# A change to a kernel

A Trainium2 kernel in raw Bass. Each change is traced through the code before it is run; then its result is given, and at the end why.

## The inputs

The reference program's inputs, by name, type and shape:

~~~text
x: float32 [6250, 512]
src: int32 [100000]
dst: int32 [100000]
L0_gnn_t_emb: float32 [256]
L0_gnn_W: float32 [512, 512]
L0_gnn_b: float32 [512]
L0_gnn_Wt: float32 [256, 512]
L0_gnn_bt: float32 [512]
L1_gnn_Wl1: float32 [512, 512]
L1_gnn_Wr1: float32 [512, 512]
L1_gnn_b1: float32 [512]
L1_gnn_Wl2: float32 [512, 512]
L1_gnn_Wr2: float32 [512, 512]
L1_gnn_b2: float32 [512]
~~~

## The kernel

This version passes the check below. Parts that the changes do not touch are left out, as marked.

~~~python
import concourse.bass as bass
from concourse import mybir
from contextlib import ExitStack
def gnn_resnorm(nc, x, src, dst, t_emb, w0, b0, wt, bt, wl1t, wr1t, b1, wl2t, wr2t, b2, out):
    fp32, f32r, bf16 = mybir.dt.float32, mybir.dt.float32r, mybir.dt.bfloat16
    i32, u16 = mybir.dt.int32, mybir.dt.uint16
    ALU, ACT, AX = mybir.AluOpType, mybir.ActivationFunctionType, mybir.AxisListType
    N, D = x.shape
    E = src.shape[0]
    P = 128
    T = -(-N // P)
    TAIL = N - (T - 1) * P
    KD = D // P
    KE = t_emb.shape[0] // P
    EPS = 1e-5
    CH = 2
    GROUP = CH * P
    NG = -(-E // GROUP)
    SLOTS = 8
    HR = 4
    NS = -(-(NG + T - 1) // SLOTS) * SLOTS
    NW = NS // HR
    SB = -(-NS // P)
    PR = 4
    LEAD = 3
    DEV_LAG = PR + 1
    NORM_LAG = DEV_LAG + 1
    STORE_LAG = DEV_LAG + NORM_LAG + 1
    WPAD = 2
    ROOT_RATE = T / (0.55 * NS / HR)
    SKIP = 65535.0
    NL = 3
    EC = -(-E // P)
    HB = 34
    EPAD = (NG + 1) * GROUP
    NB, BT = 7, T // 7
    assert EC % HB == 0 and NB * BT == T and NS % SLOTS == 0 and SLOTS % HR == 0 and HB % 2 == 0
    ctx = ExitStack()
    with ctx:
        def sb(name, shape, dt, scope=ctx):
            return scope.enter_context(nc.sbuf_tensor(name, shape, dt))
        def pb(name, shape, dt):
            return ctx.enter_context(nc.psum_tensor(name, shape, dt))
        def sem(name):
            return ctx.enter_context(nc.semaphore(name))
        src_rows = nc.dram_tensor("src_rows", [NG + 1, GROUP], i32, kind="Internal").ap()
        dst_rows = nc.dram_tensor("dst_rows", [NG + 1, GROUP], i32, kind="Internal").ap()
        tables = [nc.dram_tensor(f"table{n}", [(T + 2) * P, D], fp32, kind="Internal").ap() for n in range(NL)]
        X = sb("X", [P, T, D], fp32)
        idx_tab = sb("idx_tab", [P, CH, SB * P], u16)
        loc_tab = sb("loc_tab", [P, CH, SB * P], bf16)
        flags = sb("flags", [1, SB * P], i32)
        ended = sb("ended", [1, WPAD + P], i32)
        rooted = sb("rooted", [1, WPAD + P], i32)
        brow = sb("brow", [P, D], fp32)
        ones = sb("ones", [P, P], fp32)
        ident = sb("ident", [P, P], fp32)
        iota_row = sb("iota_row", [P, P], bf16)
        zeros = sb("zeros", [P, P], bf16)
        dinv = sb("dinv", [P, T], fp32)
        rcnt = sb("rcnt", [P, T], fp32)
        sums = sb("sums", [P, T], fp32)
        root = sb("root", [P, T], fp32)
        sqsum = sb("sqsum", [P, T], fp32)
        eps = sb("eps", [P, 1], fp32)
        idx_ring = sb("idx_ring", [P, 2, CH, SLOTS], i32)
        early = ExitStack()
        dst_nat = sb("dst_nat", [P, EC], i32, early)
        dst_hi_i = sb("dst_hi_i", [P, EC], i32, early)
        dst_lo_i = sb("dst_lo_i", [P, EC], i32, early)
        dst_hi = sb("dst_hi", [P, EC], bf16, early)
        dst_lo = sb("dst_lo", [P, EC], bf16, early)
        iota_lo = sb("iota_lo", [P, P, HB], bf16, early)
        oh_lo = sb("oh_lo", [P, 2 * P * HB], bf16, early)
        oh_hi = sb("oh_hi", [P, 2 * T * HB], bf16, early)
        hpad = sb("hpad", [1, EPAD - E], i32, early)
        early.close()
        mid = ExitStack()
        stage = sb("stage", [P, 2, BT, D], fp32, mid)
        srow = sb("srow", [P, SB, GROUP], i32, mid)
        drow = sb("drow", [P, SB, GROUP], i32, mid)
        locf = sb("locf", [P, SB, GROUP], fp32, mid)
        idxf = sb("idxf", [P, SB, GROUP], fp32, mid)
        off_lo = sb("off_lo", [P, SB, GROUP], fp32, mid)
        late_wt = sb("late_wt", [P, KE, D], fp32, mid)
# ... lines 86 to 88 left out
        end_t = sb("end_t", [P, T], fp32, mid)
        grp_f = sb("grp_f", [P, 2, T], fp32, mid)
        grp_i = sb("grp_i", [P, 2, T], i32, mid)
        grp_s = sb("grp_s", [P, 2, T], i32, mid)
        steps_t = sb("steps_t", [P, T], fp32, mid)
        send_t = sb("send_t", [P, T], fp32, mid)
        shift_t = sb("shift_t", [P, T], fp32, mid)
        iota_t = sb("iota_t", [P, T + 1], fp32, mid)
# ... lines 97 to 100 left out
        grp_sf = sb("grp_sf", [P, SB], fp32, mid)
        grp_si = sb("grp_si", [P, SB], i32, mid)
        flag_s = sb("flag_s", [P, SB], fp32, mid)
        next_s = sb("next_s", [P, SB], fp32, mid)
        ended_w = sb("ended_w", [P, 1], fp32, mid)
        rooted_w = sb("rooted_w", [P, 2], fp32, mid)
        win_end = sb("win_end", [P, 1], fp32, mid)
        mid.close()
        hi = sb("hi", [P, SLOTS, CH, D], f32r)
        oh = sb("oh", [P, SLOTS, CH, P], f32r)
        W = sb("W", [P, 2, KD, D], fp32)
        selfbuf = sb("selfbuf", [P, D], fp32)
        agg = sb("agg", [P, D], fp32)
        selfT = sb("selfT", [P, D], fp32)
        aggT = sb("aggT", [P, D], fp32)
        hbuf = sb("hbuf", [P, D], fp32)
        raw = sb("raw", [P, SLOTS, CH, D], fp32)
        sum_ps = pb("sum_ps", [P, D], fp32)
        aggT_ps = pb("aggT_ps", [P, D], fp32)
        selfT_ps = pb("selfT_ps", [P, D], fp32)
        prod_ps = pb("prod_ps", [P, PR * D], fp32)
        root_ps = pb("root_ps", [P, D], fp32)
        hist_ps = root_ps
        tmp_ps = [prod_ps[:, n * D:(n + 1) * D] for n in range(3)]
        names = """edges_copied pad_made dst_loaded x_loaded consts_made oh_ready oh_used hist_done deg_made
            total_ps sched_ready rows_gathered tabs_ps tabs_read tabs_made loads_done bias_ps bias_made
            staged stage_stored0 stage_stored1 zero_stored w_loaded chain lo_ready zeroed gathered hi_ready
            pe_done self_loaded sum_ready agg_ready aggT_done aggT_ready prod_ready prod_read
            selfT_done selfT_ready root_ready root_added root_taken
            mean_ready squares_made rstd_ready norm_ready x_stored h_stored h_ready x_reloaded idx_copied
            out_stored flags_ps slot_claimed x_tail_zero""".split()
        S = {n: sem(n) for n in names}
        slot_full = [sem(f"slot_full{n}") for n in range(SLOTS)]
        block = ctx.enter_context(nc.Block())
        X2 = X[:, :, :].rearrange("p t d -> p (t d)")
        lo = raw[:, :, :, :].bitcast(f32r)
        def tile_of_x(t1):
            return X2[:, bass.ds(t1 * D - D, D)]
        def column(per_node, t1):
            return per_node[:, bass.ds(t1 - 1, 1)]
        def product(t1):
            return prod_ps[:, bass.ds((t1 % PR) * D, D)]
        def by_end_of(eng, row, w):
            return eng.value_load(row[0:1, bass.ds(w + WPAD, 1)], min_val=0, max_val=T + 1)
        def lagged(t1, lag):
            return nc.s_assert_within(t1 - lag, 1, T, skip_runtime_bounds_check_because="the first tiles are left out")
        def each(eng, first, end, part, most=T):
            with eng.If(end > first):
                with eng.Fori(first, end) as t:
                    part(nc.s_assert_within(t + 1, 1, most, skip_runtime_bounds_check_because="a tile of the graph"))
                eng.nop()
        @block.sync
        def _(sp):
            full = E // GROUP * GROUP
            for rows, edges in ((src_rows, src), (dst_rows, dst)):
                flat = rows.rearrange("g e -> (g e)")
                sp.dma_start(flat[0:full].rearrange("(g e) -> g e", e=GROUP),
                             edges[0:full].rearrange("(g e) -> g e", e=GROUP)).then_inc(S["edges_copied"], 16)
                sp.dma_start(flat[full:E].rearrange("(a e) -> a e", a=1),
                             edges[full:E].rearrange("(a e) -> a e", a=1)).then_inc(S["edges_copied"], 16)
                if rows is src_rows:
                    sp.wait_ge(S["pad_made"], 1)
                sp.dma_start(flat[E:EPAD].rearrange("(a e) -> a e", a=1),
                             hpad[0:1, 0:EPAD - E]).then_inc(S["edges_copied"], 16)
            sp.wait_ge(S["edges_copied"], 6 * 16)
            flat = dst_rows.rearrange("g e -> (g e)")
            sp.dma_start(dst_nat[:, :], flat[0:P * EC].rearrange("(p c) -> p c", p=P)).then_inc(S["dst_loaded"], 16)
            sp.wait_ge(S["x_tail_zero"], 1)
            sp.dma_start(X[0:TAIL, T - 1, :], x[(T - 1) * P:N, :]).then_inc(S["x_loaded"], 16)
            for a in range(0, T - 1, 8):
                sp.dma_start(X[:, a:a + 8, :],
                             x[a * P:(a + 8) * P, :].rearrange("(t p) d -> p t d", p=P)).then_inc(S["x_loaded"], 16)
            sp.wait_ge(S["hist_done"], 1)
            for p0, row in ((0, b0), (1, bt)):
                sp.dma_start(brow[p0:p0 + 1, :], row.rearrange("(a d) -> a d", a=1)).then_inc(S["loads_done"], 16)
            for k in range(KE):
                sp.dma_start(tcol[:, k:k + 1],
                             t_emb[k * P:(k + 1) * P].rearrange("(p a) -> p a", a=1)).then_inc(S["loads_done"], 16)
            sp.dma_start(late_wt[:, :, :], wt.rearrange("(k p) d -> p k d", p=P)).then_inc(S["loads_done"], 16)
            for L in range(NL):
                if L == 0:
                    sp.wait_ge(S["tabs_made"], 1)
                    sp.wait_ge(S["bias_made"], 1)
                    sp.wait_ge(S["stage_stored0"], 16 * 4)
                    sp.wait_ge(S["stage_stored1"], 16 * 3)
                    sp.dma_start(W[:, 0, :, :], w0.rearrange("(k p) d -> p k d", p=P)).then_inc(S["w_loaded"], 16)
                else:
                    sp.wait_ge(S["prod_ready"], T * L)
                    if L == 2:
                        sp.wait_ge(S["root_ready"], T + 2)
                    sp.dma_start(brow[0:1, :],
                                 (b1, b2)[L - 1].rearrange("(a d) -> a d", a=1)).then_inc(S["w_loaded"], 16)
                    for n, w in enumerate(((wl1t, wr1t), (wl2t, wr2t))[L - 1]):
                        sp.dma_start(W[:, n, :, :],
                                     w.rearrange("(k p) d -> p k d", p=P)).then_inc(S["w_loaded"], 16)
                with sp.Fori(0, NS, SLOTS) as s:
                    for n in range(SLOTS):
                        sp.wait_ge(slot_full[n], s * (16 * CH // SLOTS) + 16 * CH * (NS // SLOTS * L + 1))
                        sp.sem_inc(S["gathered"], 1)
        @block.gpsimd
        def _(pool):
            nc.gpsimd.memset(hpad[0:1, :], -1).then_inc(S["pad_made"], 1)
            nc.gpsimd.memset(X[:, T - 1, :], 0.0).then_inc(S["x_tail_zero"], 1)
            nc.gpsimd.iota(iota_lo[:, :, :], [[1, P], [0, HB]], base=0, channel_multiplier=0,
                           allow_small_or_imprecise_dtypes=True)
            nc.gpsimd.memset(zeros[:, :], 0.0)
            nc.gpsimd.memset(ended[0:1, 0:WPAD], 0)
            nc.gpsimd.memset(rooted[0:1, 0:WPAD], 0)
            nc.gpsimd.memset(eps[:, :], EPS)
            nc.gpsimd.memset(ident[:, :], 0.0)
            nc.gpsimd.iota(iota_row[:, :], [[1, P]], base=0, channel_multiplier=0,
                           allow_small_or_imprecise_dtypes=True).then_inc(S["consts_made"], 1)
            pool.wait_ge(S["consts_made"], 1)
            nc.gpsimd.affine_select(out=ident[:, :], in_=ident[:, :], compare_op=ALU.not_equal, fill=1.0, base=0,
                                    pattern=[[-1, P]], channel_multiplier=1).then_inc(S["consts_made"], 1)
            pool.wait_ge(S["hist_done"], 1)
            nc.gpsimd.memset(ones[:, :], 1.0)
            nc.gpsimd.iota(iota_t[:, :], [[1, T + 1]], base=0, channel_multiplier=0,
                           allow_small_or_imprecise_dtypes=True)
            nc.gpsimd.iota(iota_s[:, :], [[P, SB]], base=0, channel_multiplier=1,
                           allow_small_or_imprecise_dtypes=True).then_inc(S["consts_made"], 1)
            nc.gpsimd.memset(raw[:, :, :, :], 0.0).then_inc(S["zeroed"], 1)
            pool.wait_ge(S["sched_ready"], 1)
            for q in range(SB):
                for rows, buf in ((src_rows, srow), (dst_rows, drow)):
                    nc.gpsimd.indirect_dma_start(
                        out=buf[:, q, :], out_offset=None, in_=rows[:, :],
                        in_offset=bass.IndirectOffsetOnAxis(ap=grp_si[:, q:q + 1], axis=0),
                    ).then_inc(S["rows_gathered"], 16)
            pool.wait_ge(S["tabs_made"], 1)
            pool.wait_ge(S["zero_stored"], 16 * NL)
            last_row = pool.to_reg(N - 1)
            for L in range(NL):
                if L == 0:
                    pool.wait_ge(S["stage_stored0"], 16 * 4)
                    pool.wait_ge(S["stage_stored1"], 16 * 3)
                elif L == 1:
                    pool.wait_ge(S["x_stored"], 16 * T)
                else:
                    pool.wait_ge(S["h_stored"], 16 * (T + DEV_LAG + 1))
                def gather(s, half):
                    nc.gpsimd.tensor_copy(idx_ring[:, half, :, :],
                                          idx_tab[:, :, bass.ds(s, SLOTS)]).then_inc(S["idx_copied"], SLOTS)
                    pool.wait_ge(S["idx_copied"], s + (NS * L + SLOTS))
                    for n in range(SLOTS):
                        pool.wait_ge(S["pe_done"], s + (NS * L + n + 1))
                        pool.sem_inc(S["slot_claimed"], 1)
                        for j in range(CH):
# ... lines 249 to 261 left out
        def _(dve):
            v = nc.vector
            count = [0]
            def link(ins):
                count[0] += 1
                ins.then_inc(S["chain"], 1)
                dve.wait_ge(S["chain"], count[0])
            dve.sem_inc(S["prod_read"], PR)
            dve.sem_inc(S["mean_ready"], DEV_LAG)
            dve.sem_inc(S["rstd_ready"], NORM_LAG)
            dve.sem_inc(S["norm_ready"], STORE_LAG)
            dve.wait_ge(S["dst_loaded"], 16)
            v.tensor_scalar(dst_hi_i[:, :], dst_nat[:, :], 7, None, ALU.arith_shift_right)
            link(v.tensor_scalar(dst_lo_i[:, :], dst_nat[:, :], P - 1, None, ALU.bitwise_and))
            v.tensor_copy(dst_hi[:, :], dst_hi_i[:, :])
            link(v.tensor_copy(dst_lo[:, :], dst_lo_i[:, :]))
            dve.wait_ge(S["consts_made"], 1)
            with dve.Fori(0, EC // HB) as b:
                dve.wait_ge(S["oh_used"], b + 1)
                lo_b = dst_lo[:, bass.ds(b * HB, HB)].unsqueeze(1).to_broadcast([P, P, HB])
                hi_b = dst_hi[:, bass.ds(b * HB, HB)].unsqueeze(1).to_broadcast([P, T, HB])
                v.tensor_tensor(oh_lo[:, bass.ds((b % 2) * (P * HB), P * HB)].rearrange("p (a c) -> p a c", c=HB),
                                iota_lo[:, :, :], lo_b, ALU.is_equal)
                v.tensor_tensor(oh_hi[:, bass.ds((b % 2) * (T * HB), T * HB)].rearrange("p (a c) -> p a c", c=HB),
                                iota_lo[:, 0:T, :], hi_b, ALU.is_equal).then_inc(S["oh_ready"], 1)
            dve.wait_ge(S["hist_done"], 1)
            dve.wait_ge(S["consts_made"], 3)
            link(v.tensor_copy(cnt[:, :], hist_ps[:, 0:T]))
            link(v.tensor_scalar(rcnt[:, :], cnt[:, :], 1.0, None, ALU.max))
            v.tensor_scalar(dinv[:, :], cnt[:, :], 1.0, None, ALU.add).then_inc(S["deg_made"], 1)
            link(v.reciprocal(rcnt[:, :], rcnt[:, :]))
            dve.wait_ge(S["deg_made"], 2)
            v.reciprocal(dinv[:, :], dinv[:, :]).then_inc(S["deg_made"], 1)
            dve.wait_ge(S["total_ps"], 1)
            link(v.tensor_copy(n_t[:, :], tmp_ps[0][:, 0:T]))
            link(v.tensor_tensor_scan(end_t[:, :], ones[:, 0:T], n_t[:, :], 0.0, ALU.mult, ALU.add))
            v.tensor_tensor(grp_f[:, 0, :], end_t[:, :], n_t[:, :], ALU.subtract)
            link(v.tensor_scalar(grp_f[:, 1, :], end_t[:, :], -1.0, None, ALU.add))
            link(v.tensor_copy(grp_i[:, :, :], grp_f[:, :, :]))
            link(v.tensor_scalar(grp_s[:, :, :], grp_i[:, :, :], 8, None, ALU.arith_shift_right))
            link(v.tensor_copy(grp_f[:, :, :], grp_s[:, :, :]))
            link(v.tensor_tensor(steps_t[:, :], grp_f[:, 1, :], grp_f[:, 0, :], ALU.subtract))
            link(v.tensor_scalar(steps_t[:, :], steps_t[:, :], 1.0, 1.0, ALU.add, ALU.max))
            link(v.tensor_tensor_scan(send_t[:, :], ones[:, 0:T], steps_t[:, :], 0.0, ALU.mult, ALU.add))
            link(v.tensor_tensor(shift_t[:, :], grp_f[:, 0, :], send_t[:, :], ALU.subtract))
            v.tensor_tensor(shift_t[:, :], shift_t[:, :], steps_t[:, :], ALU.add)
            v.tensor_scalar(win_end[:, :], iota_s[:, 0:1], float(HR), float(HR), ALU.mult, ALU.add)
            link(v.tensor_scalar(next_s[:, :], iota_s[:, :], 1.0, None, ALU.add))
            v.tensor_scalar(pick[:, 2, 0, :], send_t[:, :], win_end[:, :], 0.0, ALU.is_le, ALU.add,
                            accum_out=ended_w[:, :])
            v.tensor_scalar(rooted_w[:, 1:2], next_s[:, 0:1], ROOT_RATE, None, ALU.mult)
            for q in range(SB):
                v.tensor_scalar(pick[:, 0, q, 0:T - 1], send_t[:, 0:T - 1], iota_s[:, q:q + 1], 0.0, ALU.is_le,
# ... lines 315 to 338 left out
            v.tensor_scalar(idxf[:, :, :], idxf[:, :, :], SKIP, None, ALU.min)
            v.tensor_scalar(locf[:, :, :], locf[:, :, :], -1.0, float(P), ALU.max, ALU.min).then_inc(S["tabs_ps"], 1)
            for j in range(CH):
                dve.wait_ge(S["tabs_ps"], 2 + j)
# ... lines 343 to 351 left out
            def own_rows(L, r):
                with dve.If(r > 1):
                    prev = nc.s_assert_within(r - 1, 1, T, skip_runtime_bounds_check_because="round 1 is left out")
                    dve.wait_ge(S["root_ready"], r + (T + 1) * (L - 1))
                    if L == 1:
                        v.tensor_copy(tile_of_x(prev), root_ps[:, :]).then_inc(S["root_added"], 1)
                    else:
                        v.tensor_tensor(tile_of_x(prev), root_ps[:, :], tile_of_x(prev),
                                        ALU.add).then_inc(S["root_added"], 1)
                dve.nop()
            def finish(L, t1):
# ... lines 363 to 365 left out
                if L == 1:
                    v.tensor_tensor(tile_of_x(t1), product(t1), tile_of_x(t1), ALU.add).then_inc(S["prod_read"], 1)
                    return
                v.scalar_tensor_tensor(tile_of_x(t1), product(t1), 1.0, tile_of_x(t1), ALU.mult, ALU.add,
                                       accum_out=column(sums, t1)).then_inc(S["prod_read"], 1)
                dve.wait_ge(S["prod_read"], t1 + (T * L + PR))
                v.tensor_scalar(column(sums, t1), column(sums, t1), -1.0 / D, None,
                                ALU.mult).then_inc(S["mean_ready"], 1)
                with dve.If(t1 > NORM_LAG):
                    norm(L, lagged(t1, NORM_LAG))
                dve.nop()
            def norm(L, t1):
                ends = L // 2 * T
                dve.wait_ge(S["root_taken"], t1 + (ends + NORM_LAG))
                v.reciprocal(column(root, t1), column(root, t1)).then_inc(S["rstd_ready"], 1)
                dve.wait_ge(S["rstd_ready"], t1 + (ends + NORM_LAG))
                v.tensor_scalar(tile_of_x(t1), tile_of_x(t1), column(sums, t1), column(root, t1), ALU.add,
                                ALU.mult).then_inc(S["norm_ready"], 1)
            for L in range(NL):
                if L == 2:
                    dve.wait_ge(S["x_reloaded"], 16 * T)
                def step(b, n):
                    s = b * SLOTS + (NS * L + n + 1)
                    dve.wait_ge(S["gathered"], s)
                    for j in range(CH):
                        v.tensor_scalar(oh[:, n, j, :], iota_row[:, :],
                                        loc_tab[:, j, bass.ds(b * SLOTS + n, 1)], None, ALU.is_equal)
                    dve.wait_ge(S["hi_ready"], s)
                    v.tensor_tensor(lo[:, n, :, :], raw[:, n, :, :], hi[:, n, :, :].bitcast(fp32),
                                    ALU.subtract).then_inc(S["lo_ready"], 1)
                def tiles_of(w, part):
                    each(dve, by_end_of(dve, ended, w - 1), by_end_of(dve, ended, w), lambda t1: part(L, t1))
                def own_rounds(w):
                    if L > 0:
                        each(dve, by_end_of(dve, rooted, w - 1), by_end_of(dve, rooted, w),
                             lambda r: own_rows(L, r), T + 1)
# ... lines 402 to 415 left out
        def _(act):
# ... lines 417 to 420 left out
            act.sem_inc(S["root_taken"], NORM_LAG)
            act.wait_ge(S["consts_made"], 1)
            act.wait_ge(S["deg_made"], 1)
            a.activation(dinv[:, :], dinv[:, :], ACT.Sqrt).then_inc(S["deg_made"], 1)
# ... lines 425 to 446 left out
            def scale_sums(L, t1):
                scale = (dinv, rcnt, rcnt)[L]
                act.wait_ge(S["sum_ready"], t1 + T * L)
                a.activation(agg[:, :], sum_ps[:, :], ACT.Copy,
                             scale=scale[:, bass.ds(t1 - 1, 1)]).then_inc(S["agg_ready"], 1)
                if L == 0:
                    act.dma_start(selfbuf[:, :], tables[L][bass.ds(t1 * P, P), :]).then_inc(S["self_loaded"], 16)
                act.wait_ge(S["aggT_done"], t1 + T * L)
                a.activation(aggT[:, :], aggT_ps[:, :], ACT.Copy).then_inc(S["aggT_ready"], 1)
                with act.If(t1 > DEV_LAG):
                    if L == 1:
# ... lines 458 to 465 left out
            def own_rows(L, r):
                act.wait_ge(S["selfT_done"], r + (T + 2) * (L - 1))
                a.activation(selfT[:, :], selfT_ps[:, :], ACT.Copy).then_inc(S["selfT_ready"], 1)
                act.dma_start(selfbuf[:, :], tables[L][bass.ds(r * P, P), :]).then_inc(S["self_loaded"], 16)
            def deviation(L, t1):
                act.wait_ge(S["mean_ready"], t1 + (L // 2 * T + DEV_LAG))
                a.activation(hbuf[:, :], tile_of_x(t1), ACT.Square, bias=column(sums, t1),
                             accum_out=column(sqsum, t1)).then_inc(S["squares_made"], 1)
                act.wait_ge(S["squares_made"], t1 + (L // 2 * T + DEV_LAG))
                a.activation(column(root, t1), column(sqsum, t1), ACT.Sqrt, scale=1.0 / D,
                             bias=eps[:, 0:1]).then_inc(S["root_taken"], 1)
            def store(L, t1):
                if L == 1:
# ... lines 479 to 481 left out
                    act.wait_ge(S["h_ready"], t1 + DEV_LAG)
                    act.dma_start(tables[2][bass.ds(t1 * P - P, P), :], hbuf[:, :]).then_inc(S["h_stored"], 16)
                    act.dma_start(tile_of_x(t1), tables[1][bass.ds(t1 * P - P, P), :]).then_inc(S["x_reloaded"], 16)
                    return
                act.wait_ge(S["norm_ready"], t1 + (L // 2 * T + STORE_LAG))
                if L == 0:
                    act.dma_start(tables[1][bass.ds(t1 * P - P, P), :], tile_of_x(t1)).then_inc(S["x_stored"], 16)
                else:
                    full = nc.s_assert_within(t1, 1, T - 1, skip_runtime_bounds_check_because="not the last tile")
                    act.dma_start(out[bass.ds(full * P - P, P), :], tile_of_x(full)).then_inc(S["out_stored"], 16)
            for L in range(NL):
                if L == 1:
# ... lines 494 to 498 left out
                act.dma_start(selfbuf[:, :], tables[L][0:P, :]).then_inc(S["self_loaded"], 16)
                def round_rows(base, n):
                    act.wait_ge(S["gathered"], base + (NS * L + n + 1))
                    a.activation(hi[:, n % SLOTS, :, :], raw[:, n % SLOTS, :, :], ACT.Copy).then_inc(S["hi_ready"], 1)
                def sums_of_step(base, n):
                    last_of = act.value_load(flags[0:1, bass.ds(base + n, 1)], min_val=0, max_val=T)
                    with act.If(last_of > 0):
                        scale_sums(L, nc.s_assert_within(last_of, 1, T,
                                                         skip_runtime_bounds_check_because="the flag is not zero"))
                def own_rounds(w):
                    if L > 0:
                        each(act, by_end_of(act, rooted, w - 1), by_end_of(act, rooted, w),
                             lambda r: own_rows(L, r), T + 1)
                def steps(base, w0, final):
                    for n in range(SLOTS):
                        w = w0 + n // HR
                        if not (final and n + LEAD >= SLOTS):
                            round_rows(base, n + LEAD)
                        sums_of_step(base, n)
                        if n % HR == 0:
                            own_rounds(w - 1)
                for n in range(LEAD):
                    round_rows(0, n)
                with act.Fori(0, NS // SLOTS - 1) as b:
                    steps(b * SLOTS, b * (SLOTS // HR), False)
                steps(NS - SLOTS, NW - SLOTS // HR, True)
                own_rounds(NW - 1)
                for t1 in range(T - DEV_LAG + 1, T + 1):
                    (store if L == 1 else deviation)(L, t1)
                if L != 1:
                    for t1 in range(T - STORE_LAG + 1, T + (L == 0)):
# ... lines 530 to 535 left out
        def _(pe):
            mm = nc.tensor.matmul
            def clear(bank, cols, n=1):
                return mm(bank[:, 0:cols], zeros[:, :], zeros[:, 0:1].to_broadcast([P, cols]), start=True, stop=False,
                          skip_group_check=True)
            pe.sem_inc(S["oh_used"], 2)
            pe.sem_inc(S["root_added"], 1)
            pe.sem_inc(S["root_ready"], 1)
            pe.sem_inc(S["pe_done"], SLOTS)
            pe.wait_ge(S["consts_made"], 2)
            clear(hist_ps, T)
            with pe.Fori(0, EC // HB) as b:
                pe.wait_ge(S["oh_ready"], b + 1)
                lo_b = oh_lo[:, bass.ds((b % 2) * (P * HB), P * HB)].rearrange("p (a c) -> p a c", c=HB)
                hi_b = oh_hi[:, bass.ds((b % 2) * (T * HB), T * HB)].rearrange("p (a c) -> p a c", c=HB)
                for c in range(HB):
                    last = mm(hist_ps[:, 0:T], lo_b[:, :, c], hi_b[:, :, c], start=False, stop=False,
                              skip_group_check=True)
                last.then_inc(S["oh_used"], 1)
            mm(hist_ps[:, 0:T], zeros[:, :], zeros[:, 0:T], start=False, stop=True,
               skip_group_check=True).then_inc(S["hist_done"], 1)
            pe.wait_ge(S["consts_made"], 3)
            pe.wait_ge(S["deg_made"], 1)
            mm(tmp_ps[0][:, 0:T], ones[:, :], cnt[:, :], start=True, stop=True).then_inc(S["total_ps"], 1)
            pe.wait_ge(S["loads_done"], 16 * (3 + KE))
            for k in range(KE):
                mm(selfT_ps[0:1, :], tcol[:, k:k + 1], late_wt[:, k, :], start=(k == 0), stop=False)
            mm(selfT_ps[0:1, :], ones[0:2, 0:1], brow[0:2, :], start=False, stop=True).then_inc(S["bias_ps"], 1)
            pe.wait_ge(S["bias_made"], 1)
            pe.wait_ge(S["tabs_ps"], 1)
            for q in range(SB):
                nc.tensor.transpose(tmp_ps[2][0:1, q * P:(q + 1) * P], flag_s[:, q:q + 1], ident[:, :])
            nc.tensor.transpose(hist_ps[0:1, 0:P], ended_w[:, :], ident[:, :])
            last = nc.tensor.transpose(hist_ps[0:1, P:2 * P], rooted_w[:, 0:1], ident[:, :])
            last.then_inc(S["flags_ps"], 1)
            for j in range(CH):
                if j > 0:
                    pe.wait_ge(S["tabs_read"], j)
                for q in range(SB):
                    nc.tensor.transpose(tmp_ps[0][:, q * P:(q + 1) * P], idxf[:, q, j * P:(j + 1) * P], ident[:, :])
# ... lines 576 to 578 left out
                last.then_inc(S["tabs_ps"], 1)
            pe.wait_ge(S["tabs_made"], 1)
            def take_sums(L, t1):
                tile = t1 + T * L
                if L == 0:
                    pe.wait_ge(S["self_loaded"], t1 * 16)
                    mm(sum_ps[:, :], ident[:, :], selfbuf[:, :], start=False, stop=True,
                       skip_group_check=True).then_inc(S["sum_ready"], 1)
                else:
                    mm(sum_ps[:, 0:1], zeros[:, :], zeros[:, 0:1], start=False, stop=True,
                       skip_group_check=True).then_inc(S["sum_ready"], 1)
                pe.wait_ge(S["agg_ready"], tile)
                for k in range(KD):
                    last = nc.tensor.transpose(aggT_ps[:, k * P:(k + 1) * P], agg[:, k * P:(k + 1) * P], ident[:, :])
                last.then_inc(S["aggT_done"], 1)
                clear(sum_ps, D)
                pe.wait_ge(S["prod_read"], tile)
                if L == 0:
                    mm(product(t1), ones[0:1, :], brow[0:1, :], start=True, stop=False)
                pe.wait_ge(S["aggT_ready"], tile)
                by_weights(product(t1), aggT, 0, S["prod_ready"], L > 0)
            def by_weights(out_ps, xT, n, done, open_bank):
                for k in range(KD):
                    last = mm(out_ps, xT[:, k * P:(k + 1) * P], W[:, n, k, :], start=(open_bank and k == 0),
                              stop=(k == KD - 1))
                last.then_inc(done, 1)
            def own_rows(L, r):
                pe.wait_ge(S["root_added"], r + T * (L - 1))
                pe.wait_ge(S["selfT_ready"], r + (T + 1) * (L - 1))
                mm(root_ps[:, :], ones[0:1, :], brow[0:1, :], start=True, stop=False)
                by_weights(root_ps[:, :], selfT, 1, S["root_ready"], False)
                pe.wait_ge(S["self_loaded"], (r + (T + 1 + (T + 2) * (L - 1) + 1)) * 16)
                transpose_own()
            def transpose_own():
                for k in range(KD):
                    last = nc.tensor.transpose(selfT_ps[:, k * P:(k + 1) * P], selfbuf[:, k * P:(k + 1) * P],
                                               ident[:, :])
                last.then_inc(S["selfT_done"], 1)
            clear(sum_ps, D)
            for L in range(NL):
                pe.wait_ge(S["w_loaded"], 16 * (1 + 3 * L))
                if L > 0:
                    pe.wait_ge(S["self_loaded"], (T + 1 + (T + 2) * (L - 1) + 1) * 16)
                    transpose_own()
                def window_parts(w):
                    if L > 0:
                        each(pe, by_end_of(pe, rooted, w - 2), by_end_of(pe, rooted, w - 1),
                             lambda r: own_rows(L, r), T + 1)
                with pe.Fori(0, NS // SLOTS) as b:
                    for n in range(SLOTS):
                        last_of = pe.value_load(flags[0:1, bass.ds(b * SLOTS + n, 1)], min_val=0, max_val=T)
                        pe.wait_ge(S["lo_ready"], b * SLOTS + (NS * L + n + 1))
                        for half in (hi[:, n, :, :], lo[:, n, :, :]):
                            for j in range(CH):
                                last = mm(sum_ps[:, :], oh[:, n, j, :], half[:, j, :], start=False, stop=False,
                                          skip_group_check=True)
                        last.then_inc(S["pe_done"], 1)
                        if n % HR == 1:
                            window_parts(b * (SLOTS // HR) + n // HR)
                        with pe.If(last_of > 0):
                            take_sums(L, nc.s_assert_within(last_of, 1, T,
                                                            skip_runtime_bounds_check_because="the flag is not zero"))
                window_parts(NW)
_INS = ['x', 'src', 'dst', 'L0_gnn_t_emb', 'L0_gnn_W', 'L0_gnn_b', 'L0_gnn_Wt', 'L0_gnn_bt', 'L1_gnn_Wl1', 'L1_gnn_Wr1',
        'L1_gnn_b1', 'L1_gnn_Wl2', 'L1_gnn_Wr2', 'L1_gnn_b2']
_TRANSPOSED = ('L1_gnn_Wl1', 'L1_gnn_Wr1', 'L1_gnn_Wl2', 'L1_gnn_Wr2')
def build(nc, arrays):
    args = [nc.dram_tensor(f"in_{n}", arrays[f"in_{n}"].shape, mybir.dt.from_np(arrays[f"in_{n}"].dtype),
                           kind="ExternalInput").ap() for n in _INS]
    out = nc.dram_tensor("out_0", arrays["in_x"].shape, mybir.dt.float32, kind="ExternalOutput").ap()
    gnn_resnorm(nc, *args, out)
def kernel(**inputs):
    import numpy as np
    import concourse.bacc as bacc
    from concourse.bass_utils import run_bass_kernel_spmd
    nc = bacc.Bacc("TRN2", target_bir_lowering=False, num_devices=1)
    arrays = {}
    for n in _INS:
        w = np.asarray(inputs[n])
        arrays[f"in_{n}"] = np.ascontiguousarray(w.T if n in _TRANSPOSED else w)
    build(nc, arrays)
    return run_bass_kernel_spmd(nc, [arrays], core_ids=[0]).results[0]["out_0"]
~~~

## The check

Each version is built for the chip and then run in the instruction-level simulator with its race detector on. The run must end, and the outputs must be finite and agree with the reference within bounds. A version can fail by a data race, a semaphore race, a deadlock, NaN or inf, wrong values, a read of memory that it has not written, or a refusal by the build. The simulator fills memory that was never written with NaN and refuses most reads of bytes that still belong to an earlier tile.

## Change 1, to the kernel above

~~~diff
--- before.py
+++ after.py
@@ -63,6 +63,7 @@
         root = sb("root", [P, T], fp32)
         sqsum = sb("sqsum", [P, T], fp32)
         eps = sb("eps", [P, 1], fp32)
+        unsorted = sb("unsorted", [1, 8], i32)
         idx_ring = sb("idx_ring", [P, 2, CH, SLOTS], i32)
         early = ExitStack()
         dst_nat = sb("dst_nat", [P, EC], i32, early)
@@ -73,6 +74,11 @@
         iota_lo = sb("iota_lo", [P, P, HB], bf16, early)
         oh_lo = sb("oh_lo", [P, 2 * P * HB], bf16, early)
         oh_hi = sb("oh_hi", [P, 2 * T * HB], bf16, early)
+        dst_next = sb("dst_next", [P, EC], i32, early)
+        next_hi_i = sb("next_hi_i", [P, EC], i32, early)
+        next_hi = sb("next_hi", [P, EC], bf16, early)
+        falls = sb("falls", [P, EC], bf16, early)
+        fall_sum = sb("fall_sum", [P, 1], fp32, early)
         hpad = sb("hpad", [1, EPAD - E], i32, early)
         early.close()
         mid = ExitStack()
@@ -114,6 +120,20 @@
         selfT = sb("selfT", [P, D], fp32)
         aggT = sb("aggT", [P, D], fp32)
         hbuf = sb("hbuf", [P, D], fp32)
+        sort = ExitStack()
+        sort_src = sb("sort_src", [P, EC], i32, sort)
+        sort_dst = sb("sort_dst", [P, EC], i32, sort)
+        sort_tile_i = sb("sort_tile_i", [P, EC], i32, sort)
+        sort_tile = sb("sort_tile", [P, EC], fp32, sort)
+        sort_skip = sb("sort_skip", [P, EC], fp32, sort)
+        before = sb("before", [P, P], fp32, sort)
+        not_before = sb("not_before", [P, P], fp32, sort)
+        sort_oh = sb("sort_oh", [P, T], fp32, sort)
+        sort_at = sb("sort_at", [P, 2, T], fp32, sort)
+        place = sb("place", [P, 1], fp32, sort)
+        place_i = sb("place_i", [P, 1], i32, sort)
+        edge_val = sb("edge_val", [P, 2], i32, sort)
+        sort.close()
         raw = sb("raw", [P, SLOTS, CH, D], fp32)
         sum_ps = pb("sum_ps", [P, D], fp32)
         aggT_ps = pb("aggT_ps", [P, D], fp32)
@@ -129,6 +149,8 @@
             selfT_done selfT_ready root_ready root_added root_taken
             mean_ready squares_made rstd_ready norm_ready x_stored h_stored h_ready x_reloaded idx_copied
             out_stored flags_ps slot_claimed x_tail_zero""".split()
+        names += """order_read order_ps order_known sort_loaded sort_consts sort_oh_made sort_ranked sort_placed sort_read
+            sort_counted sort_scattered sort_done""".split()
         S = {n: sem(n) for n in names}
         slot_full = [sem(f"slot_full{n}") for n in range(SLOTS)]
         block = ctx.enter_context(nc.Block())
@@ -165,6 +187,7 @@
             sp.wait_ge(S["edges_copied"], 6 * 16)
             flat = dst_rows.rearrange("g e -> (g e)")
             sp.dma_start(dst_nat[:, :], flat[0:P * EC].rearrange("(p c) -> p c", p=P)).then_inc(S["dst_loaded"], 16)
+            sp.dma_start(dst_next[:, :], flat[1:P * EC + 1].rearrange("(p c) -> p c", p=P)).then_inc(S["dst_loaded"], 16)
             sp.wait_ge(S["x_tail_zero"], 1)
             sp.dma_start(X[0:TAIL, T - 1, :], x[(T - 1) * P:N, :]).then_inc(S["x_loaded"], 16)
             for a in range(0, T - 1, 8):
@@ -177,6 +200,12 @@
                 sp.dma_start(tcol[:, k:k + 1],
                              t_emb[k * P:(k + 1) * P].rearrange("(p a) -> p a", a=1)).then_inc(S["loads_done"], 16)
             sp.dma_start(late_wt[:, :, :], wt.rearrange("(k p) d -> p k d", p=P)).then_inc(S["loads_done"], 16)
+            sp.wait_ge(S["order_known"], 1)
+            with sp.If(sp.value_load(unsorted[0:1, 0:1], min_val=0, max_val=EPAD) > 0):
+                for rows, buf in ((src_rows, sort_src), (dst_rows, sort_dst)):
+                    flat = rows.rearrange("g e -> (g e)")
+                    sp.dma_start(buf[:, :], flat[0:P * EC].rearrange("(p c) -> p c", p=P)).then_inc(S["sort_loaded"], 16)
+            sp.nop()
             for L in range(NL):
                 if L == 0:
                     sp.wait_ge(S["tabs_made"], 1)
@@ -204,6 +233,7 @@
             nc.gpsimd.iota(iota_lo[:, :, :], [[1, P], [0, HB]], base=0, channel_multiplier=0,
                            allow_small_or_imprecise_dtypes=True)
             nc.gpsimd.memset(zeros[:, :], 0.0)
+            nc.gpsimd.memset(ones[:, :], 1.0)
             nc.gpsimd.memset(ended[0:1, 0:WPAD], 0)
             nc.gpsimd.memset(rooted[0:1, 0:WPAD], 0)
             nc.gpsimd.memset(eps[:, :], EPS)
@@ -214,11 +244,28 @@
             nc.gpsimd.affine_select(out=ident[:, :], in_=ident[:, :], compare_op=ALU.not_equal, fill=1.0, base=0,
                                     pattern=[[-1, P]], channel_multiplier=1).then_inc(S["consts_made"], 1)
             pool.wait_ge(S["hist_done"], 1)
-            nc.gpsimd.memset(ones[:, :], 1.0)
             nc.gpsimd.iota(iota_t[:, :], [[1, T + 1]], base=0, channel_multiplier=0,
                            allow_small_or_imprecise_dtypes=True)
             nc.gpsimd.iota(iota_s[:, :], [[P, SB]], base=0, channel_multiplier=1,
                            allow_small_or_imprecise_dtypes=True).then_inc(S["consts_made"], 1)
+            pool.wait_ge(S["order_known"], 1)
+            with pool.If(pool.value_load(unsorted[0:1, 0:1], min_val=0, max_val=EPAD) > 0):
+                nc.gpsimd.affine_select(out=before[:, :], in_=ones[:, :], compare_op=ALU.is_gt, fill=0.0, base=0,
+                                        pattern=[[1, P]], channel_multiplier=-1)
+                nc.gpsimd.affine_select(out=not_before[:, :], in_=ones[:, :], compare_op=ALU.is_ge, fill=0.0, base=0,
+                                        pattern=[[-1, P]], channel_multiplier=1).then_inc(S["sort_consts"], 1)
+                last_edge = pool.to_reg(E - 1)
+                with pool.Fori(0, EC) as c:
+                    pool.wait_ge(S["sort_placed"], c + 1)
+                    for k, rows in enumerate((src_rows, dst_rows)):
+                        pool.nop()
+                        nc.gpsimd.indirect_dma_start(
+                            out=rows.rearrange("g (e a) -> (g e) a", a=1),
+                            out_offset=bass.IndirectOffsetOnAxis(ap=place_i[:, 0:1], axis=0),
+                            in_=edge_val[:, k:k + 1], in_offset=None,
+                            bounds_check=last_edge, oob_is_err=False).then_inc(S["sort_scattered"], 16)
+                pool.wait_ge(S["sort_done"], 2)
+            pool.nop()
             nc.gpsimd.memset(raw[:, :, :, :], 0.0).then_inc(S["zeroed"], 1)
             pool.wait_ge(S["sched_ready"], 1)
             for q in range(SB):
@@ -270,11 +317,16 @@
             dve.sem_inc(S["mean_ready"], DEV_LAG)
             dve.sem_inc(S["rstd_ready"], NORM_LAG)
             dve.sem_inc(S["norm_ready"], STORE_LAG)
-            dve.wait_ge(S["dst_loaded"], 16)
+            dve.wait_ge(S["dst_loaded"], 32)
             v.tensor_scalar(dst_hi_i[:, :], dst_nat[:, :], 7, None, ALU.arith_shift_right)
             link(v.tensor_scalar(dst_lo_i[:, :], dst_nat[:, :], P - 1, None, ALU.bitwise_and))
             v.tensor_copy(dst_hi[:, :], dst_hi_i[:, :])
+            v.tensor_scalar(next_hi_i[:, :], dst_next[:, :], 7, None, ALU.arith_shift_right)
             link(v.tensor_copy(dst_lo[:, :], dst_lo_i[:, :]))
+            link(v.tensor_copy(next_hi[:, :], next_hi_i[:, :]))
+            link(v.tensor_tensor(falls[:, :], dst_hi[:, :], next_hi[:, :], ALU.is_gt))
+            v.scalar_tensor_tensor(falls[:, :], next_hi[:, :], 0.0, falls[:, :], ALU.is_ge, ALU.mult,
+                                   accum_out=fall_sum[:, :]).then_inc(S["order_read"], 1)
             dve.wait_ge(S["consts_made"], 1)
             with dve.Fori(0, EC // HB) as b:
                 dve.wait_ge(S["oh_used"], b + 1)
@@ -285,6 +337,7 @@
                 v.tensor_tensor(oh_hi[:, bass.ds((b % 2) * (T * HB), T * HB)].rearrange("p (a c) -> p a c", c=HB),
                                 iota_lo[:, 0:T, :], hi_b, ALU.is_equal).then_inc(S["oh_ready"], 1)
             dve.wait_ge(S["hist_done"], 1)
+            v.tensor_copy(unsorted[0:1, 0:1], aggT_ps[0:1, 0:1]).then_inc(S["order_known"], 1)
             dve.wait_ge(S["consts_made"], 3)
             link(v.tensor_copy(cnt[:, :], hist_ps[:, 0:T]))
             link(v.tensor_scalar(rcnt[:, :], cnt[:, :], 1.0, None, ALU.max))
@@ -297,6 +350,36 @@
             link(v.tensor_tensor_scan(end_t[:, :], ones[:, 0:T], n_t[:, :], 0.0, ALU.mult, ALU.add))
             v.tensor_tensor(grp_f[:, 0, :], end_t[:, :], n_t[:, :], ALU.subtract)
             link(v.tensor_scalar(grp_f[:, 1, :], end_t[:, :], -1.0, None, ALU.add))
+            dve.wait_ge(S["order_known"], 1)
+            with dve.If(dve.value_load(unsorted[0:1, 0:1], min_val=0, max_val=EPAD) > 0):
+                dve.wait_ge(S["sort_loaded"], 32)
+                dve.wait_ge(S["sort_consts"], 1)
+                link(v.tensor_scalar(sort_tile_i[:, :], sort_dst[:, :], 7, None, ALU.arith_shift_right))
+                link(v.tensor_copy(sort_tile[:, :], sort_tile_i[:, :]))
+                v.tensor_scalar(sort_skip[:, :], sort_tile[:, :], 0.0, float(2 * EPAD), ALU.is_lt,
+                                ALU.mult).then_inc(S["sort_done"], 1)
+                dve.wait_ge(S["sort_done"], 1)
+                with dve.Fori(0, EC) as c:
+                    col = bass.ds(c, 1)
+                    v.tensor_scalar(sort_oh[:, :], iota_t[:, 0:T], sort_tile[:, col], None,
+                                    ALU.is_equal).then_inc(S["sort_oh_made"], 1)
+                    v.tensor_copy(edge_val[:, 0:1], sort_src[:, col])
+                    v.tensor_copy(edge_val[:, 1:2], sort_dst[:, col])
+                    dve.wait_ge(S["sort_ranked"], c + 1)
+                    v.tensor_tensor(sort_at[:, 0, :], aggT_ps[:, 0:T], grp_f[:, 0, :],
+                                    ALU.add).then_inc(S["sort_read"], 1)
+                    dve.wait_ge(S["sort_read"], c * 3 + 1)
+                    v.scalar_tensor_tensor(sort_at[:, 1, :], sort_at[:, 0, :], 1.0, sort_oh[:, :], ALU.mult, ALU.mult,
+                                           accum_out=place[:, :]).then_inc(S["sort_read"], 1)
+                    dve.wait_ge(S["sort_read"], c * 3 + 2)
+                    v.tensor_tensor(place_i[:, :], place[:, :], sort_skip[:, col],
+                                    ALU.add).then_inc(S["sort_read"], 1)
+                    dve.wait_ge(S["sort_read"], c * 3 + 3)
+                    dve.sem_inc(S["sort_placed"], 1)
+                    dve.wait_ge(S["sort_counted"], c + 1)
+                    dve.wait_ge(S["sort_scattered"], (c + 1) * 32)
+                dve.sem_inc(S["sort_done"], 1)
+            dve.nop()
             link(v.tensor_copy(grp_i[:, :, :], grp_f[:, :, :]))
             link(v.tensor_scalar(grp_s[:, :, :], grp_i[:, :, :], 8, None, ALU.arith_shift_right))
             link(v.tensor_copy(grp_f[:, :, :], grp_s[:, :, :]))
@@ -552,11 +635,23 @@
                     last = mm(hist_ps[:, 0:T], lo_b[:, :, c], hi_b[:, :, c], start=False, stop=False,
                               skip_group_check=True)
                 last.then_inc(S["oh_used"], 1)
+            pe.wait_ge(S["order_read"], 1)
+            mm(aggT_ps[0:1, 0:1], fall_sum[:, :], ones[:, 0:1], start=True, stop=True)
             mm(hist_ps[:, 0:T], zeros[:, :], zeros[:, 0:T], start=False, stop=True,
                skip_group_check=True).then_inc(S["hist_done"], 1)
-            pe.wait_ge(S["consts_made"], 3)
             pe.wait_ge(S["deg_made"], 1)
             mm(tmp_ps[0][:, 0:T], ones[:, :], cnt[:, :], start=True, stop=True).then_inc(S["total_ps"], 1)
+            pe.wait_ge(S["order_known"], 1)
+            with pe.If(pe.value_load(unsorted[0:1, 0:1], min_val=0, max_val=EPAD) > 0):
+                clear(aggT_ps, T)
+                with pe.Fori(0, EC) as c:
+                    pe.wait_ge(S["sort_oh_made"], c + 1)
+                    mm(aggT_ps[:, 0:T], before[:, :], sort_oh[:, :], start=False, stop=True,
+                       skip_group_check=True).then_inc(S["sort_ranked"], 1)
+                    pe.wait_ge(S["sort_read"], c * 3 + 1)
+                    mm(aggT_ps[:, 0:T], not_before[:, :], sort_oh[:, :], start=False, stop=True,
+                       skip_group_check=True).then_inc(S["sort_counted"], 1)
+            pe.nop()
             pe.wait_ge(S["loads_done"], 16 * (3 + KE))
             for k in range(KE):
                 mm(selfT_ps[0:1, :], tcol[:, k:k + 1], late_wt[:, k, :], start=(k == 0), stop=False)
~~~

### Trace

1. The diff, in order:
 - Persistent SBUF gains `unsorted` [1, 8] i32.
 - Scope `early` gains `dst_next`, `next_hi_i`, `next_hi`, `falls`, `fall_sum`.
 - A new scope `sort` sits between `hbuf` and `raw` and closes before `raw`, so its buffers share `raw`'s addresses.
 - Twelve semaphores are added.
 - SP: a second `dst_loaded` DMA, and a conditional load of `sort_src` and `sort_dst`.
 - Pool: the memset of `ones` moves earlier, and a conditional scatter precedes the memset of `raw`.
 - DVE: `dst_loaded` is awaited at 32, falls are counted into `fall_sum`, `aggT_ps` is copied to `unsorted`, and a conditional ranking loop is added.
 - PE: a matmul into `aggT_ps[0:1, 0:1]`, the `consts_made` 3 wait is removed, and a conditional counting loop is added.

2. Sizes. `T` is a multiple of 7, and the loads of eight tiles up to `T - 1` suggest T = 49. `EC % 34 == 0` fits EC = 782 (E near 100000), which gives NG = 391, NS = 440, SB = 4. `tmp_ps[..., SB*P]` then needs D = 512, so each D-wide PSUM slice is one 2 KiB bank: sum, aggT, selfT, root, and four for prod.

3. Does `unsorted` overflow SBUF? In bytes under those sizes: X 100352; idx_tab, loc_tab, flags, brow 8192; ended and rooted 1040; ones and ident 1024; iota_row and zeros 512; five [P, T] tables 980; eps 4; idx_ring 128. That is 112232. Then hi 32768, oh 8192, W 16384, five D rows 10240, raw 32768: 100352. The total is 212584. The Trainium skill's SBUF page gives about 208 KiB usable, 212992 bytes. Rounding each tensor up to 32 bytes adds 216, giving 212800; `unsorted` brings it to 212832. It fits, with next to nothing to spare.

4. Does `sort` outgrow `raw`? Five EC rows are 15640 bytes; `before` and `not_before` 1024; `sort_oh` and `sort_at` 588; the rest tens. About 17.3 KB against 32768. `early` was about 47 KB and becomes about 56 KB, well below `raw`'s end.

5. Does larger `early` meet a new writer too soon? `mid` lies over it. SP's `tcol` and `late_wt` loads follow `sp.wait_ge(S["hist_done"], 1)`, and Pool's `iota_t` follows its own such wait. The last read of the new early buffers is PE's `mm(aggT_ps[0:1, 0:1], fall_sum[:, :], ones[:, 0:1], ...)`, which precedes the matmul that increments `hist_done`. The TensorE page states matmuls complete in program order, so that increment covers the read. Of the other added buffers, `next_hi` and `falls` are last read by the DVE instruction behind `order_read`, which PE awaits, and `dst_next` and `next_hi_i` by earlier DVE instructions. `hpad` moved, but its DMA is covered by `edges_copied` at 96.

6. `dst_next` reads flat[1 : 100097]; EPAD = 392 * 256 = 100352, so it is inside, and all six copies are complete before it. Both DMAs add 16 to `dst_loaded`; only the full 32 releases DVE. No intermediate value is used.

7. The DVE prelude. `next_hi_i` is issued before `link(v.tensor_copy(dst_lo...))`; DVE runs in order, so the wait on that later instruction also stands behind `next_hi_i`. `next_hi` is linked before `falls`, and `falls` is linked before the in-place `scalar_tensor_tensor`. Every input has a writer under that name.

8. What value results? For edges ordered by destination tile, `dst_hi > next_hi` is 0 at each real pair. At the last edge next is -1, shifted to -1, and `is_ge` 0 gives 0, which removes the pad's fall. Between pads, -1 > -1 is 0. Every product in every partition is 0, so whether the accumulator adds or combines by `mult`, `fall_sum` is 0. Tile numbers to 48 are exact in bf16. The original schedule takes group ranges from cumulative counts, which needs edges ordered by tile; since that version passes, the check's edges are so ordered and `unsorted` is 0.

9. Is `ones` ready for the new matmul? Its memset now precedes the `iota_row` iota that raises `consts_made` to 1, and the affine_select raises it to 2 only after Pool waits. PE waits for 2 before `clear(hist_ps, T)`. Pool instructions are not a barrier across cores, but each core handles its own partitions in order and the later instruction completes only when all cores have. `ones` is persistent and not aliased. So the move is covered.

10. The removed PE wait at 3. Its next matmul uses `ones` and `cnt`. PE still waits `deg_made` 1, incremented by DVE after `dve.wait_ge(S["consts_made"], 3)`, so even the old condition holds transitively.

11. `aggT_ps` traffic. PE writes one element with start=True in its own bank; the open histogram group is in `root_ps`'s bank, so its bits are not cleared. DVE reads after `hist_done`. PE's next work goes to `tmp_ps[0]`, another bank. PE's next write to `aggT_ps`, conditional or in `take_sums`, is behind `pe.wait_ge(S["order_known"], 1)`. No same-bank pair is unordered.

12. Deadlock? `order_read` rises before DVE's histogram loop, so PE's wait after its loop is met. `hist_done` then releases DVE, which raises `order_known` with no other dependency. SP, Pool and PE wait on it, each after issuing what DVE needs up to there; SP has already issued `loads_done`. Pool's `consts_made` 3 also comes before its `order_known` wait. No cycle.

13. The branches. SP, Pool, DVE and PE load `unsorted[0:1, 0:1]` after `order_known`, and only that element, written by the copy. With 0, all four skip, so no sort semaphore is raised or awaited outside them. ACT takes no part.

14. The taken branch, briefly. Trip c = 0: `sort_oh_made` 1, rank matmul, `sort_ranked` 1, DVE read, `sort_read` 1, counting matmul, `sort_read` 3, `sort_placed` 1, scatters to 32, next trip. At c = 781 the waits are 782, 782*32, and 2344 to 2346. `sort_done` reaches 2 before Pool clears `raw`. Counts agree. PE rewrites `aggT_ps` only after the DVE read. Operands are SBUF or DRAM for Pool, PSUM only for PE and DVE. Whether `accum_out` with `mult, mult` sums would matter only here.

15. Does the late `raw` memset lose anything? `zeroed` still rises once, in the skipped branch after one extra wait. In the skipped branch nothing writes `sort` buffers, so `raw` has no foreign occupant.

16. Weighing. No fault was found on the path the data takes. The riskiest new access is DVE's read of `aggT_ps[0:1, 0:1]` after an unsignalled matmul, closed by `hist_done` on the later PE matmul. Residual doubt is the tight SBUF total and the builder's acceptance of the conditional scatter and its operands. The forecast is a pass.

Verdict before the run: it passes the check (chance of passing: 80 in 100).

### Result

The version deadlocked.

~~~text
DeadlockException: Deadlock detected!
simulate(): machine quiescent with 17 timeline(s) still parked — deadlock:
  core 0 I-244: parked on SemWait { wait: SyncWait { sync_type: semaphore, id: 110, ant_name: Some("sched_ready"), wait_mode: sem_ge_imm, wait_value: Some(1), wait_reg: None }, receive_overhead_ns: 8 }
  core 0 I-2586: parked on SemWait { wait: SyncWait { sync_type: semaphore, id: 114, ant_name: Some("tabs_made"), wait_mode: sem_ge_imm, wait_value: Some(1), wait_reg: None }, receive_overhead_ns: 4 }
  core 0 I-7577: parked on SemWait { wait: SyncWait { sync_type: semaphore, id: 117, ant_name: Some("bias_made"), wait_mode: sem_ge_imm, wait_value: Some(1), wait_reg: None }, receive_overhead_ns: 12 }
  core 0 I-868: parked on SemWait { wait: SyncWait { sync_type: semaphore, id: 123, ant_name: Some("chain"), wait_mode: sem_ge_imm, wait_value: Some(13), wait_reg: None }, receive_overhead_ns: 7 }
[cut]
~~~

## Trying a fix

The cut message shows the wait of I-868 for `chain` at 13. `link` adds to the Python counter `count[0]` while the kernel is built, whatever branch the chip takes. Four calls precede the histogram loop and six follow it up to `grp_f[:, 1, :]`, which makes 10. The calls on `sort_tile_i` and `sort_tile` inside the new `dve.If` become 11 and 12. With `unsorted` 0 their increments are skipped, so `link(v.tensor_copy(grp_i...))` raises `chain` to 11 and waits for 13. DVE then never supplies `sched_ready` or `tabs_made`. This repair keeps conditional increments off `chain` but still orders the three chained instructions of the taken branch. `sort_done` serves only that branch, so it can count them, with Pool's final wait raised from 2 to 4. No other printed branch calls `link`.

~~~diff
--- before.py
+++ after.py
@@ -265,5 +265,5 @@
                             in_=edge_val[:, k:k + 1], in_offset=None,
                             bounds_check=last_edge, oob_is_err=False).then_inc(S["sort_scattered"], 16)
-                pool.wait_ge(S["sort_done"], 2)
+                pool.wait_ge(S["sort_done"], 4)
             pool.nop()
             nc.gpsimd.memset(raw[:, :, :, :], 0.0).then_inc(S["zeroed"], 1)
@@ -355,9 +355,12 @@
                 dve.wait_ge(S["sort_loaded"], 32)
                 dve.wait_ge(S["sort_consts"], 1)
-                link(v.tensor_scalar(sort_tile_i[:, :], sort_dst[:, :], 7, None, ALU.arith_shift_right))
-                link(v.tensor_copy(sort_tile[:, :], sort_tile_i[:, :]))
+                v.tensor_scalar(sort_tile_i[:, :], sort_dst[:, :], 7, None,
+                                ALU.arith_shift_right).then_inc(S["sort_done"], 1)
+                dve.wait_ge(S["sort_done"], 1)
+                v.tensor_copy(sort_tile[:, :], sort_tile_i[:, :]).then_inc(S["sort_done"], 1)
+                dve.wait_ge(S["sort_done"], 2)
                 v.tensor_scalar(sort_skip[:, :], sort_tile[:, :], 0.0, float(2 * EPAD), ALU.is_lt,
                                 ALU.mult).then_inc(S["sort_done"], 1)
-                dve.wait_ge(S["sort_done"], 1)
+                dve.wait_ge(S["sort_done"], 3)
                 with dve.Fori(0, EC) as c:
                     col = bass.ds(c, 1)
~~~

With the branch skipped, `grp_i` now raises `chain` to 11 and waits for 11, so the schedule chain continues. With it taken, `sort_done` reaches 3 before the loop and 4 after it, where Pool waits for 4. No buffer or semaphore is added. The remaining risk is a fault later in the schedule that the early stop hid; the moved memset of `ones` looks covered by `consts_made`, and the new scope addresses by `hist_done`. Chance of passing: 88 in 100.

The patched version passed the check.

The run confirms that the mismatch on `chain` was the fault and that none behind it stops this check; the patched version was not run on a chip. The patch cures the fault and gives up neither overlap nor any part of the change. The taken branch, with `sort_done` counted to 4, is not shown to work, since `unsorted` is 0 here. That DVE supplies `sched_ready` and `tabs_made` was a guess at left-out lines, likely but not printed.

## Why change 1 failed

The rule: a wait that is reached whether or not a runtime branch is taken must not count increments that are made only when the branch is taken, unless the awaited value is reached on every path. Here the wait value comes from `link`, which does `count[0] += 1` in Python and then emits a wait for that number. Before the change, no printed runtime branch called `link`, so both counts rose together. A chip would hang as well: the code leaves the wait unsatisfiable, and the Trainium skill's page on hangs lists that cause.

The trace in hindsight. Step 13 went wrong. It treated the skipped branch as harmless because "no sort semaphore is raised or awaited outside them". That is true of the sort semaphores, but the branch also held two `link` calls, which use `chain`. The helper's body was never opened.

Step 7 relied on `link` in the prelude without noting where its number comes from. Step 12 declared no cycle but followed only `order_read`, `order_known`, `hist_done`, `loads_done` and `consts_made`. Step 14 declared that counts agree for the taken path and left `chain` out. Step 16 then found no fault on the path the data takes, which is the path that hangs, and placed its residual doubt elsewhere.

Step 8, which derives `unsorted` equal to 0, holds and supplied half of the answer. Counting the `link` calls before, inside and after the branch would have supplied the other half.

To carry over. When a change puts a runtime `If` around calls to a helper that counts waits in Python, compute the semaphore's value after the branch on both the taken and the skipped path and compare it with the next wait.
